# A change to a kernel

A Trainium2 kernel in raw Bass. Each change is traced through the code before it is run; then its result is given, and at the end why.

## The inputs

From the reference program:

~~~python
kernel_name = 'mk_adj_resnorm_d1_adj_r2_ecdd06'
_drawn_inputs = setup_inputs
def setup_inputs(seed: int=0):
    np.random.seed(seed)
    _w = jnp.asarray
    def _rec_inputs():
        import jax
        import jax.numpy as jnp
        _gk = jax.random.key(seed)
        x = 7.22e-05 + 1 * jax.random.normal(jax.random.fold_in(_gk, 1), (4096, 512), jnp.float32)
        _w = (1.0 + jnp.arange(4096, dtype=jnp.float32)) ** (-0.5)
        _w = _w / _w.mean()
        _pij = jnp.clip(0.000488281 * _w[:, None] * _w[None, :], 0.0, 1.0)
        _a = jax.random.uniform(jax.random.fold_in(_gk, 2), (4096, 4096)) < _pij
        _af = _a.astype(jnp.float32)
        adj = _af
        return (x, adj)
    x, adj = _rec_inputs()
    def _L0_gnn_setup():
        import jax, jax.numpy as jnp
        import numpy as np
        N = 4096
        D = 512
        key = jax.random.key(seed)
        ks = jax.random.split(key, 13)
        w_scale = 1.0 / np.sqrt(D)
        inp = {'query': jax.random.normal(ks[0], (N, D), dtype=jnp.float32), 'key': jax.random.normal(ks[1], (N, D), dtype=jnp.float32), 'value': jax.random.normal(ks[2], (N, D), dtype=jnp.float32), 'adj_matrix': jax.random.randint(ks[3], (N, N), 0, 2).astype(jnp.float32), 'Wq': jax.random.normal(ks[4], (D, D), dtype=jnp.float32) * w_scale, 'bq': jax.random.normal(ks[5], (D,), dtype=jnp.float32) * 0.01, 'Wk': jax.random.normal(ks[6], (D, D), dtype=jnp.float32) * w_scale, 'bk': jax.random.normal(ks[7], (D,), dtype=jnp.float32) * 0.01, 'Wv': jax.random.normal(ks[8], (D, D), dtype=jnp.float32) * w_scale, 'bv': jax.random.normal(ks[9], (D,), dtype=jnp.float32) * 0.01, 'Wm': jax.random.normal(ks[10], (D, D), dtype=jnp.float32) * w_scale, 'bm': jax.random.normal(ks[11], (D,), dtype=jnp.float32) * 0.01}
        return inp
    _L0_gnn_all = _L0_gnn_setup()
    _L0_gnn_in = {k: v for k, v in _L0_gnn_all.items() if k in ('key', 'value', 'Wq', 'bq', 'Wk', 'bk', 'Wv', 'bv', 'Wm', 'bm')}
    del _L0_gnn_all
    return {'x': x, 'adj': adj, 'L0_gnn_key': _L0_gnn_in['key'], 'L0_gnn_value': _L0_gnn_in['value'], 'L0_gnn_Wq': _L0_gnn_in['Wq'], 'L0_gnn_bq': _L0_gnn_in['bq'], 'L0_gnn_Wk': _L0_gnn_in['Wk'], 'L0_gnn_bk': _L0_gnn_in['bk'], 'L0_gnn_Wv': _L0_gnn_in['Wv'], 'L0_gnn_bv': _L0_gnn_in['bv'], 'L0_gnn_Wm': _L0_gnn_in['Wm'], 'L0_gnn_bm': _L0_gnn_in['bm']}
def setup_inputs(seed=0):
    import zlib
    import numpy as np
    out = dict(_drawn_inputs(seed))
    spreads = {}
    factors = {'L0_gnn_bq': 61.364, 'L0_gnn_bk': 64.0, 'L0_gnn_bv': 6.99, 'L0_gnn_bm': 6.509}
    for name, (base, spread) in spreads.items():
        noise = np.random.default_rng([zlib.crc32(name.encode()), seed]).standard_normal(out[name].shape)
        drawn = base * np.exp(spread * noise) if base else spread * noise
        out[name] = jnp.asarray(drawn.astype(out[name].dtype))
    for name, factor in factors.items():
        out[name] = (out[name] * factor).astype(out[name].dtype)
    return out
~~~

## The kernel

This version passes the check below. Parts that the changes do not touch are left out, as marked.

~~~python
from contextlib import ExitStack, contextmanager
import concourse.bass as bass
from concourse import mybir
F32 = mybir.dt.float32
BF16 = mybir.dt.bfloat16
I32 = mybir.dt.int32
ALU = mybir.AluOpType
ACT = mybir.ActivationFunctionType
AX_X = mybir.AxisListType.X
P = 128
N = 4096
D = 512
DC = D // P
T = 35
TP = 36
R = 118
ROWS = T * P
QR = 4 * R
NG = 16
GK = N // NG
K4 = GK // P
CH = 2
SLOTS = CH * P
GS = SLOTS // NG
SPC = P // NG
MAXR = -(-GK // GS)
NB = N // 512
QBL = TP // 4
BATCH = (8, 8, 8, 8, 3)
START = (0, 8, 16, 24, 32)
LB = len(BATCH)
BT = max(BATCH)
CELLS = BT * NG
LIST = 32
PASSES = LIST // 8
ROUND_PASSES = GS // 8
SHIFTS = 8
ROOM = SLOTS - 2
KD = 6
VD = 3
AD = 6
XB = 5
YB = 8
VS = 3
QB = 2
AB = 4
AF = R * 16
INV_SCALE = 1.0 / float(N) ** 0.5
MASKED = -1e9
TINY = 1e-5
EPS = 1e-5
C_ID = 0
C_DESC = C_ID + P
C_GRP = C_DESC + GK
C_SEL = C_GRP + P
C_SUMS = C_SEL + BT
C_BIT = C_SUMS + CELLS
C_BA = C_BIT + SHIFTS
C_THR = C_BA + T
C_NEG = C_THR + MAXR
C_EPS = C_NEG + 1
C_B = C_EPS + 1
C_ALL = C_B + 3 * DC
S_BETA = SLOTS - 2
S_REST = SLOTS - 1
def build(nc, adj_tiles, adj_cols, key, valueT, x, xT, wq, wk, wv, wmT, bm, consts, table, out):
    with ExitStack() as ctx:
        def sb(name, shape, dt=F32):
            return ctx.enter_context(nc.sbuf_tensor(name, shape, dt))
        def sem(name):
            return ctx.enter_context(nc.semaphore(name))
        bank = [ctx.enter_context(nc.psum_tensor(f"bank{i}", [P, 512], F32)) for i in range(8)]
# ... lines 73 to 81 left out
        ones = sb("ones", [P, P])
        M = sb("M", [P, DC, D])
# ... lines 84 to 100 left out
        AW = R * K4 * NG
# ... lines 102 to 114 left out
        O = big[:, :].rearrange("p (t d) -> p t d", t=TP)
# ... lines 116 to 127 left out
        probT = sb("probT", [P, 2, CH * R])
# ... lines 129 to 137 left out
        G = y_buf[:, 0:DC, :]
# ... lines 139 to 180 left out
        spare_sb = sem("spare_sb")
# ... lines 182 to 210 left out
        q_ps = sem("q_ps")
        q_sb = sem("q_sb")
        c_sb = sem("c_sb")
        keyT_sb = sem("keyT_sb")
        keyT_adjT_ps = sem("keyT_adjT_ps")
        adjT_sb = sem("adjT_sb")
        score_probT_ps = sem("score_probT_ps")
        prod_sb = sem("prod_sb")
        tiny_sb = sem("tiny_sb")
        max_sb = sem("max_sb")
# ... lines 221 to 225 left out
        probT_sb = sem("probT_sb")
        pv_ps = sem("pv_ps")
        y_sb = sem("y_sb")
# ... lines 229 to 279 left out
        out_tiles = out.rearrange("(t r) d -> t r d", r=P)
        table_blocks = table.rearrange("(b r k) d -> b r k d", k=4, r=P)
        HD = D // 2
        half_bank = (bank[5][0:R, 0:HD], bank[7][0:R, 0:HD])
        key_bank = (bank[0], bank[1])
        FIRST = 19
        TREES = ({0: [FIRST, FIRST + 1]} | {i: [FIRST + i + 1] for i in range(1, 8)}
                 | {i: [FIRST + i] for i in range(9, 13)} | {i: [FIRST + i - 4] for i in range(17, 20)})
        LIST_AT = {2: 5, 3: 13, 4: 21}
        STEPS = 5
        COUNTS = 28
        UNITS = NB * DC
        QUNITS = QBL * DC
        AHEAD = DC + 1
        LAST_QUERY = QUNITS - 1 - AHEAD
        CATCH_UP = LAST_QUERY + 1
        V_SLOT = (0, 1, 2, 0, 1, 2, 0, 1)
        V_USES = [V_SLOT.count(i) for i in range(VS)]
        def one_tile(ap, t):
            return ap[bass.ds(t, 1)].rearrange("a p d -> p (a d)")
        def wait_apart(eng, s, value):
            eng.wait_ge(s, value)
            eng.sem_inc(passed, 1)
        def trees_of(i):
            return [t for t in TREES.get(i, []) if t < T]
        def list_step(i):
            for b, at in LIST_AT.items():
                if at <= i < at + STEPS:
                    return b, i - at
            return None, None
        def sqrt_of(i):
            last = {T - 3: [T - 7, T - 6, T - 5], T - 1: [T - 4, T - 3, T - 2], T: [T - 1]}
            return last[i] if i in last else list(range(i - 6, i - 2)) if i % 4 == 2 and 6 <= i < T - 3 else []
        def finish_of(i):
            if i == T:
                return [T - 2, T - 1]
            if i == T - 3:
                return sqrt_of(i - 2)[2:]
            if i >= T - 2:
                ready = sqrt_of(T - 3)
                return ready[:2] if i == T - 2 else ready[2:] + sqrt_of(i)[:2]
            ahead = [sqrt_of(i - k) for k in range(1, 4)]
            return ahead[0][0:2] if ahead[0] else ahead[1][2:3] if ahead[1] else ahead[2][3:4]
        def values_of(i):
            if i < CATCH_UP:
                return [i - 2] if i >= 2 else []
            return [i - 2, i - 1] if i == CATCH_UP else [i - 1]
        def statistics_of(i):
            if i <= CATCH_UP:
                return [i - 3] if i >= 3 else []
            return [i - 3, i - 2] if i == CATCH_UP + 1 else [i - 2]
        def value_bank(t):
            return bank[7] if t == CATCH_UP - 1 else bank[5]
        def roots_before(i):
            return sum(1 for k in range(i) if sqrt_of(k))
        def scaling_of(t):
            return next(roots_before(i + 1) for i in range(T + 1) if t in sqrt_of(i))
        def scores_of(t):
            return score[:, t % 2 * SLOTS:(t % 2 + 1) * SLOTS]
        def q_unit(i):
            return AHEAD + i if AHEAD + i < QUNITS else None
        def list_bank(b):
            return bank[7] if b < 2 else bank[6]
        def slot_bank(b):
            return bank[2] if b < 2 else bank[6]
        @contextmanager
        def overflow(eng, n=None):
            if n is None:
                eng.wait_ge(rounds_ready, 1)
                n = eng.value_load(rounds_i[0:1, 0:1], min_val=0, max_val=MAXR)
            with eng.If(n > 0):
                eng.wait_ge(again, 1)
                yield n
        block = ctx.enter_context(nc.Block())
        @block.sync
        def _(sp):
            def load_xT(nb):
                sp.wait_ge(q_ps, DC * (nb - 1))
                sp.dma_start(xT_buf[nb % 2], xT[nb]).then_inc(cols_in[nb % 2], 16)
            def load_x(t):
                if t >= XB:
                    sp.wait_ge(y_sb, t - XB + 1)
                sp.dma_start(x_buf[:, t % XB, :], x_tiles[t]).then_inc(x_in[t % XB], 16)
            def store(t):
                sp.wait_ge(fin_sb, t + 1)
                sp.dma_start(out_tiles[t], y_buf[:, t % YB, :]).then_inc(stored[t % YB], 16)
            for e in range(DC):
                sp.dma_start(v_left[:, e, :], wv[e * P:(e + 1) * P, :]).then_inc(weights2_in[e], 16)
            sp.dma_start(cst[:, :], consts).then_inc(cst_in, 16)
            sp.dma_start(bm_row[:, :], bm).then_inc(bm_in, 16)
            sp.dma_start(w_left, wq.rearrange("(e p) d -> p e d", p=P)).then_inc(weights_in, 16)
            sp.dma_start(w_right, wk.rearrange("(e p) d -> p e d", p=P)).then_inc(weights_in, 16)
            for t in range(XB):
                load_x(t)
            for i in range(T + 1):
                for t in finish_of(i - 1):
                    store(t)
                if i % 4 == 0 and i // 4 + 2 < QBL:
                    load_xT(i // 4 + 2)
                if i >= 1 and i + XB - 1 < T:
                    load_x(i + XB - 1)
            store(T - 2)
            sp.wait_ge(last_sb, 1)
            sp.dma_start(out_tiles[T - 1][:, HD:D], y_buf[:, (T - 1) % YB, HD:D]).then_inc(stored[(T - 1) % YB], 16)
            sp.wait_ge(rounds_ready, 1)
            rounds = sp.value_load(rounds_i[0:1, 0:1], min_val=0, max_val=MAXR)
            for i in range(YB):
                sp.wait_ge(stored[i], 16 * (len(range(i, T, YB)) + (i == (T - 1) % YB)))
            sp.sem_inc(again, 1)
            with overflow(sp, rounds) as n:
                with sp.Fori(0, n) as r:
                    with sp.Fori(0, QBL) as nb:
                        wait_apart(sp, g_q_sb, (r * QBL + nb) * DC + 1)
                        sp.dma_start(g_xT, xT[bass.ds(nb, 1)].rearrange("a p d n -> p (a d) n")).then_inc(g_xT_in, 16)
                sp.wait_ge(g_p_all, 2)
                with sp.Fori(0, T) as t:
                    sp.dma_start(y_buf[:, 0, :], one_tile(x_tiles, t)).then_inc(g_x_in, 16)
                    wait_apart(sp, g_fin, t + 1)
                    sp.dma_start(one_tile(out_tiles, t), y_buf[:, 1, :]).then_inc(g_stored, 16)
                    wait_apart(sp, g_stored, t * 16 + 16)
        @block.gpsimd
        def _(pool):
            def load_adj(t):
                if t >= AB:
                    pool.wait_ge(adj_used, t - AB + 1)
                pool.dma_start(adj_buf[t % AB][:, 0:AW], adj_tiles[t]).then_inc(adj_in[t % AB], 16)
# ... lines 406 to 417 left out
            def gather_values(t):
                b = t % VD
                if t >= VD:
                    pool.wait_ge(pv_ps, t - VD + 1)
                for c in range(CH):
                    pool.indirect_dma_start(
                        v_g[:, b, c, :], None, table,
                        bass.IndirectOffsetOnAxis(index[:, t, c:c + 1], 0),
                        bounds_check=N - 1, oob_is_err=False,
                    ).then_inc(v_gathered[b], 16)
# ... lines 428 to 462 left out
            for i in range(3):
                for t in trees_of(i):
                    load_adj(t)
            pool.wait_ge(spare_sb, VD)
            for i in range(VS):
                pool.wait_ge(v_stored[i], 16 * V_USES[i])
            for t in range(VD):
                gather_values(t)
            for i in range(T):
                if i >= 2 and i + VD - 2 < T:
                    gather_values(i + VD - 2)
                for t in trees_of(i + 3):
                    load_adj(t)
                if i + KD < T:
# ... lines 477 to 509 left out
        def _(pe):
            bias = [cst[:, C_B + i * DC:C_B + (i + 1) * DC] for i in range(3)]
            def value_rows(t):
                nb, k = t // DC, t % DC
                if t == 0:
                    pe.wait_ge(prep_sb, DC)
                if k == 0:
                    pe.wait_ge(cols_in[nb % 2], 16 * (nb // 2 + 1))
                if t >= 2:
                    pe.wait_ge(v_sb, t - 1)
                for d in range(DC):
                    mm = nc.tensor.matmul(bank[4 + t % 2][:, :], col_buf[nb % 2][:, d, k * P:(k + 1) * P], G[:, d, :],
                                          start=(d == 0), stop=(d == DC - 1))
                mm.then_inc(v_ps, 1)
            def project(u, ps, first=0, last=DC - 1):
                nb, a = u // DC, u % DC
                if a == 0 and first == 0:
                    pe.wait_ge(cols_in[nb % 2], 16 * ((NB + nb) // 2 + 1))
                n = R * len(range(4 * nb, min(4 * nb + 4, T)))
                for d in range(first, last + 1):
                    mm = nc.tensor.matmul(ps[:, 0:n], M[:, d, a * P:(a + 1) * P], xT_buf[nb % 2][:, d, 0:n],
                                          start=(d == 0), stop=(d == DC - 1))
                if last == DC - 1:
                    mm.then_inc(q_ps, 1)
            def lists(b):
                n = BATCH[b] * NG
                pe.wait_ge(any_sb, START[b] + BATCH[b])
                if b > 2:
                    pe.wait_ge(index_ready, b * (2 * CH))
                for k in range(K4):
                    mm = nc.tensor.matmul(list_bank(b)[0:n, k * P:(k + 1) * P],
                                          any_[:, k, START[b]:START[b] + BATCH[b], :].rearrange("p t g -> p (t g)"),
                                          ident16[:, :], start=True, stop=True)
                mm.then_inc(list_ps, 1)
            def sum_counts(b):
                pe.wait_ge(counted, b + 1)
                n = BATCH[b] * NG
                nc.tensor.matmul(list_bank(b)[0:n, 64:65], sums_mask[0:n, 0:n], cell_count[0:n, b:b + 1],
                                 start=True, stop=True).then_inc(sums_ps, 1)
            def spread_slots(b):
                pe.wait_ge(shifted, (b + 1) * (2 * SHIFTS))
                n, cells = BATCH[b], BATCH[b] * NG
                for c in range(CH):
                    mm = nc.tensor.matmul(slot_bank(b)[:, c * BT:c * BT + n], dense[0][0:cells, c * P:(c + 1) * P],
                                          tile_select[0:cells, 0:n], start=True, stop=True)
                mm.then_inc(spread_ps, 1)
            def keep_clock(n):
                for _ in range(n):
                    nc.tensor.matmul(bank[7][:, 0:P], ones[:, :], ones[:, :], start=True, stop=True)
            pe.wait_ge(filled, 3)
            keep_clock(7)
            for e in range(DC):
                pe.wait_ge(weights2_in[e], 32)
                for a in range(DC):
# ... lines 564 to 603 left out
                    spread_slots(1)
            pe.wait_ge(v_sb, UNITS)
            pe.wait_ge(u_sb, 1)
            for u in range(AHEAD):
                if u == 3:
                    pe.wait_ge(wide_sum_sb, DC)
                    nc.tensor.matmul(bank[6][:, :], sel_rest, rest_sum, start=False, stop=True).then_inc(spare_ps, 1)
                if u >= 2:
                    pe.wait_ge(q_sb, u - 1)
                project(u, bank[4 + u % 2])
            pe.wait_ge(q_sb, AHEAD)
            pe.wait_ge(spare_sb, VD)
            def keys(t):
                pe.wait_ge(key_gathered[t % KD], (t // KD + 1) * (16 * CH))
                if t >= 1:
                    pe.wait_ge(keyT_sb, t * CH)
                for c in range(CH):
                    for a in range(DC):
                        nc.tensor.transpose(key_bank[c][:, a * P:(a + 1) * P], key_g[:, t % KD, c, a * P:(a + 1) * P],
                                            ident)
            def adj_transposes(t):
                pe.wait_ge(adj_gathered[t % AD], (t // AD + 1) * (16 * CH))
                if t >= 1:
                    pe.wait_ge(adjT_sb, t)
                if t == 0:
                    pe.wait_ge(index_ready, 2 * (2 * CH))
                for c in range(CH):
                    mm = nc.tensor.transpose(bank[2][0:R, c * P:(c + 1) * P], adj_g[:, t % AD, c, 0:R], ident)
                mm.then_inc(keyT_adjT_ps, 1)
            def scores(t):
                pe.wait_ge(keyT_sb, (t + 1) * CH)
                pe.wait_ge(q_sb, (t // 4 + 1) * DC)
                if t >= 1:
                    pe.wait_ge(prod_sb, t)
                for a in range(DC):
                    mm = nc.tensor.matmul(bank[3][0:R, 0:SLOTS], qT[:, t // 4 % QB, a, t % 4 * R:(t % 4 + 1) * R],
                                          keyT[:, a, :], start=(a == 0), stop=(a == DC - 1))
                if t == 0:
                    mm.then_inc(score_probT_ps, 1)
            def prob_transposes(t):
                pe.wait_ge(weight_sb, t + 1)
                pe.wait_ge(denom_sb, t + 1)
                if t >= 1:
                    pe.wait_ge(probT_sb, t)
                for c in range(CH):
                    mm = nc.tensor.transpose(bank[4][:, c * R:(c + 1) * R], scores_of(t)[0:R, c * P:(c + 1) * P],
                                             ident[0:R, 0:R])
                mm.then_inc(score_probT_ps, 1)
            def values(t):
                pe.wait_ge(probT_sb, t + 1)
                pe.wait_ge(v_gathered[t % VD], (t // VD + 1) * (16 * CH))
                if t == CATCH_UP - 1:
                    pe.wait_ge(q_sb, QUNITS)
                elif t >= 1:
                    pe.wait_ge(y_sb, t)
                if t < T - 1:
                    for c in range(CH):
                        mm = nc.tensor.matmul(value_bank(t)[0:R, :], probT[:, t % 2, c * R:(c + 1) * R], v_g[:, t % VD, c, :],
                                              start=(c == 0), stop=(c == CH - 1))
                    mm.then_inc(pv_ps, 1)
                    return
                for h in range(2):
                    for c in range(CH):
                        mm = nc.tensor.matmul(half_bank[h], probT[:, t % 2, c * R:(c + 1) * R],
                                              v_g[:, t % VD, c, h * HD:(h + 1) * HD],
                                              start=(c == 0), stop=(c == CH - 1))
                    mm.then_inc(pv_ps, 1)
            keys(0)
            adj_transposes(0)
            scores(0)
            for i in range(T + 1):
                b, step = list_step(i)
                if i + 1 < T:
                    keys(i + 1)
                    adj_transposes(i + 1)
                if values_of(i):
                    values(values_of(i)[0])
                u = q_unit(i)
                if u is not None:
                    pe.wait_ge(q_sb, u)
                    if i == 0:
                        pe.wait_ge(bits_sb, 2 * 2)
                    project(u, bank[7], 0, 1)
                if i + 1 < T:
                    scores(i + 1)
                if i == CATCH_UP:
                    values(i - 1)
                if step == 0:
                    lists(b)
                if step == 1:
# ... lines 694 to 699 left out
                        mm = nc.tensor.matmul(bank[6][0:1, k * P:k * P + CELLS], lead[:, k:k + 1], ident[0:CELLS, 0:CELLS],
                                              start=True, stop=True)
                    mm.then_inc(lead_ps, 1)
                if i == T - 1:
                    keep_clock(4)
                if i < T:
                    prob_transposes(i)
                if i == T - 1:
                    keep_clock(1)
                if u is not None:
                    project(u, bank[7], 2, 3)
            with overflow(pe) as n:
                pe.sem_inc(g_pv_ps, 1)
                with pe.Fori(0, n) as r:
                    for b in range(LB):
                        for c in range(CH):
                            wait_apart(pe, g_spread_sb, r * (LB * CH) + (b * CH + c + 1))
                            n = BATCH[b]
                            nc.tensor.matmul(bank[6][:, (b * CH + c) * BT:(b * CH + c) * BT + n], g_spread[0:n * NG, c, :],
                                             tile_select[0:n * NG, 0:n], start=True, stop=True).then_inc(g_spread_ps, 1)
                    wait_apart(pe, g_index, r * (2 * CH * LB) + 2 * CH * LB)
                    with pe.Fori(0, QBL) as nb:
# ... lines 722 to 764 left out
        def _(act):
            def load_cols(j):
                if j < NB:
                    act.dma_start(col_buf[j % 2], valueT[j]).then_inc(cols_in[j % 2], 16)
                else:
                    act.dma_start(xT_buf[j % 2], xT[j - NB]).then_inc(cols_in[j % 2], 16)
# ... lines 771 to 783 left out
            def add_values(nb, d):
                act.wait_ge(cols_in[nb % 2], 16 * (nb // 2 + 1))
                if nb + d:
                    act.wait_ge(vsum_part, nb * DC + d)
                nc.scalar.activation(v_spare, col_buf[nb % 2][:, d, :], ACT.Copy,
                                     accum_out=v_part[:, nb, d:d + 1]).then_inc(vsum_part, 1)
# ... lines 790 to 810 left out
                    nc.scalar.activation(w_row[:, :], bank[0][:, :], ACT.Identity, scale=INV_SCALE).then_inc(prep_sb, 1)
            def copy_q(u, ps):
                nb, a = u // DC, u % DC
                act.wait_ge(q_ps, u + 1)
                if u == 0:
                    act.wait_ge(u_sb, 1)
                if u in (0, DC):
                    act.wait_ge(v_stored[2 if u == 0 else 0], 16 * V_USES[2 if u == 0 else 0])
                if nb >= QB:
                    act.wait_ge(score_probT_ps, (nb - QB + 1) * 4)
                n = R * len(range(4 * nb, min(4 * nb + 4, T)))
                nc.scalar.activation(qT[:, nb % QB, a, 0:n], ps[:, 0:n], ACT.Identity, bias=u_col[:, a:a + 1]
                                     ).then_inc(q_sb, 1)
            for u in range(AHEAD):
                copy_q(u, bank[4 + u % 2])
                if u == 2:
                    act.wait_ge(spare_ps, 1)
                    act.wait_ge(gather_zeroed, 1)
                    for b in range(VD):
                        nc.scalar.activation(v_g[96:P, b, CH - 1, :], bank[6][96:P, :], ACT.Copy).then_inc(spare_sb, 1)
            def copy_keys(t):
                if t >= 1:
                    act.wait_ge(score_probT_ps, t)
                act.wait_ge(keyT_adjT_ps, t + 1)
                for c in range(CH):
                    nc.scalar.activation(keyT[:, :, c * P:(c + 1) * P],
                                         key_bank[c][:, :].rearrange("p (a k) -> p a k", a=DC), ACT.Copy
                                         ).then_inc(keyT_sb, 1)
            def copy_adj(t):
                act.wait_ge(keyT_adjT_ps, t + 1)
                if t >= 1:
                    act.wait_ge(prod_sb, t)
                nc.scalar.activation(adjT[0:R, :], bank[2][0:R, 0:SLOTS], ACT.Copy).then_inc(adjT_sb, 1)
            def sizes(t):
                act.wait_ge(prod_sb, t + 1)
                nc.scalar.activation(size[0:R, :], scores_of(t)[0:R, :], ACT.Abs).then_inc(abs_sb, 1)
            def exps(t):
                p = t % 2
                act.wait_ge(new_max_sb, t + 1)
                if t >= 2:
                    act.wait_ge(denom_sb, t - 1)
                s = scores_of(t)[0:R, :]
                nc.scalar.activation(s, s, ACT.Exp, bias=new_max[0:R, p:p + 1], accum_out=p_sum[0:R, p:p + 1]).then_inc(exp_sb, 1)
            def copy_prob(t):
                act.wait_ge(score_probT_ps, t + 2)
                if t >= 2:
                    act.wait_ge(pv_ps, t - 1)
                nc.scalar.activation(probT[:, t % 2, :], bank[4][:, 0:CH * R], ACT.Copy).then_inc(probT_sb, 1)
            def roots(i, ts):
                a, b = ts[0], ts[-1] + 1
                act.wait_ge(mean_sb, b)
                nc.scalar.activation(std[0:R, a:b], mean_var[0:R, a:b, 1], ACT.Ln, bias=cst[0:R, C_EPS:C_EPS + 1]
                                     ).then_inc(log_sb, 1)
                act.wait_ge(log_sb, roots_before(i) + 1)
                nc.scalar.activation(std[0:R, a:b], std[0:R, a:b], ACT.Exp, scale=-0.5).then_inc(std_sb, 1)
            def finish_half(t):
                y = y_buf[0:R, t % YB, 0:HD]
                act.wait_ge(shift_sb, scaling_of(t))
                nc.scalar.activation(y, y, ACT.Identity, bias=shift[0:R, t:t + 1], scale=rstd[0:R, t:t + 1]
                                     ).then_inc(fin_sb, 1)
                act.wait_ge(fin_sb, T)
                act.dma_start(out_tiles[t][:, 0:HD], y_buf[:, t % YB, 0:HD]).then_inc(stored[t % YB], 16)
            def finish(t):
                act.wait_ge(shift_sb, scaling_of(t))
                nc.scalar.activation(y_buf[0:R, t % YB, :], y_buf[0:R, t % YB, :], ACT.Identity, bias=shift[0:R, t:t + 1],
                                     scale=rstd[0:R, t:t + 1]).then_inc(fin_sb, 1)
            copy_keys(0)
            copy_adj(0)
            for i in range(T + 1):
                late = finish_of(i)
                if i <= LAST_QUERY:
                    copy_keys(i + 1)
                if i < T:
                    sizes(i)
                    if i == T - 1:
                        finish(late.pop(0))
                    if LAST_QUERY < i < T - 1:
                        copy_keys(i + 1)
                    exps(i)
                if i + 1 < T:
                    copy_adj(i + 1)
                if i < T - 1 and sqrt_of(i):
                    roots(i, sqrt_of(i))
                if i < T:
                    copy_prob(i)
                u = q_unit(i)
                if u is not None:
                    copy_q(u, bank[7])
                if i >= T - 1:
                    roots(i, sqrt_of(i))
                for t in late:
                    if t < T - 1:
                        finish(t)
# ... lines 904 to 939 left out
        def _(dve):
# ... lines 941 to 987 left out
            def cells_of(b):
                return slice(0, BATCH[b] * NG)
            def number(b):
                c = cells_of(b)
                dve.wait_ge(list_ps, b + 1)
                nc.vector.scalar_tensor_tensor(left[c, b, :], list_bank(b)[c, 0:GK], 0.0, descending[c, :],
                                               ALU.is_gt, ALU.mult).then_inc(left_sb, 1)
            def count(b):
                c = cells_of(b)
                dve.wait_ge(left_sb, b + 1)
                if b >= 1:
                    dve.wait_ge(spread_ps, b)
                    dve.wait_ge(took, b * (2 * PASSES))
                nc.vector.tensor_scalar(lw[c, :], left[c, b, :], 0.0, 0.0, ALU.is_gt, ALU.add,
                                        accum_out=cell_count[c, b:b + 1]).then_inc(counted, 1)
                for k in range(2):
                    nc.vector.memset(dense[k][c, :], 0.0).then_inc(cleared, 1)
                dve.wait_ge(counted, b + 1)
                dve.wait_ge(cleared, 2 * (b + 1))
# ... lines 1007 to 1031 left out
            def shift_lists(b, first, last):
                c = cells_of(b)
                dve.wait_ge(took, (b + 1) * (2 * PASSES))
                for k in range(first, last):
                    by = 1 << k
                    wide = min(LIST + by - 1, ROOM)
                    low, high = dense[k % 2], dense[(k + 1) % 2]
                    moved = min(wide, ROOM - by)
                    if k:
                        dve.wait_ge(shifted, b * (2 * SHIFTS) + 2 * k)
                    nc.vector.tensor_scalar(high[c, 0:wide], low[c, 0:wide], no_bit[c, k:k + 1], None, ALU.mult
                                            ).then_inc(shifted, 1)
                    dve.wait_ge(shifted, b * (2 * SHIFTS) + 2 * k + 1)
                    nc.vector.scalar_tensor_tensor(high[c, by:by + moved], low[c, 0:moved], bit[c, k:k + 1],
                                                   high[c, by:by + moved], ALU.mult, ALU.add).then_inc(shifted, 1)
# ... lines 1047 to 1056 left out
            def lead_cells():
                dve.wait_ge(counted, LB)
                dve.wait_ge(need_sb, LB)
                nc.vector.tensor_reduce(lead[:, 0:1], cell_count[:, :], AX_X, ALU.max).then_inc(lead_sb, 1)
                nc.vector.tensor_reduce(lead[:, 1:2], cell_need[:, :], AX_X, ALU.max).then_inc(lead_sb, 1)
# ... lines 1062 to 1077 left out
            def key_bias(t):
                dve.wait_ge(x_in[t % XB], 16 * (t // XB + 1))
                if t >= 1:
                    dve.wait_ge(c_sb, t)
                nc.vector.tensor_tensor_reduce(c_prod[0:R, :], x_buf[0:R, t % XB, :], w_row[0:R, :], 1.0, kappa[0:R, 0:1],
                                               ALU.mult, ALU.add, accum_out=c_cols[0:R, t:t + 1]).then_inc(c_sb, 1)
            def bias_columns():
                dve.wait_ge(prep_ps, 2 * DC + 3)
                nc.vector.tensor_scalar(u_col[:, :], bank[1][:, 0:DC], INV_SCALE, None, ALU.mult).then_inc(u_sb, 1)
# ... lines 1087 to 1125 left out
            key_bias(0)
            def soften(t):
                p = t % 2
                dve.wait_ge(score_probT_ps, t + 1)
                dve.wait_ge(adjT_sb, t + 1)
                dve.wait_ge(c_sb, t + 1)
                s = scores_of(t)[0:R, :]
                nc.vector.scalar_tensor_tensor(s, bank[3][0:R, 0:SLOTS], c_cols[0:R, t:t + 1], adjT[0:R, :],
                                               ALU.add, ALU.mult).then_inc(prod_sb, 1)
                if t < T - 1:
                    key_bias(t + 1)
                dve.wait_ge(abs_sb, t + 1)
                nc.vector.tensor_scalar(size[0:R, :], size[0:R, :], TINY, MASKED, ALU.is_lt, ALU.mult).then_inc(tiny_sb, 1)
                dve.wait_ge(tiny_sb, t + 1)
                nc.vector.tensor_tensor_reduce(s, s, size[0:R, :], 1.0, 2 * MASKED, ALU.add, ALU.max,
                                               accum_out=chunk_max[0:R, p:p + 1]).then_inc(max_sb, 1)
                dve.wait_ge(max_sb, t + 1)
                nc.vector.tensor_scalar(new_max[0:R, p:p + 1], chunk_max[0:R, p:p + 1], -1.0, -MASKED, ALU.mult, ALU.min
                                        ).then_inc(new_max_sb, 1)
            def weigh(t):
                p = t % 2
                s = scores_of(t)[0:R, :]
                rest, total = s[:, S_REST:S_REST + 1], s[:, S_BETA:S_BETA + 1]
                dve.wait_ge(exp_sb, t + 1)
                nc.vector.tensor_scalar(s[:, 0:S_BETA], s[:, 0:S_BETA], rest, None, ALU.subtract
                                        ).then_inc(weight_sb, 1)
                nc.vector.scalar_tensor_tensor(total, rest, float(N - SLOTS), p_sum[0:R, p:p + 1], ALU.mult, ALU.add
                                               ).then_inc(denom_sb, 1)
                dve.wait_ge(denom_sb, t + 1)
                nc.vector.reciprocal(r_denom[0:R, t:t + 1], total).then_inc(r_denom_sb, 1)
            def add_x(t):
                y = y_buf[0:R, t % YB, :]
                dve.wait_ge(pv_ps, t + 1)
                if t == DC:
                    dve.wait_ge(v_stored[1], 16 * V_USES[1])
                if t >= YB:
                    dve.wait_ge(stored[t % YB], 16 * (t // YB))
                dve.wait_ge(r_denom_sb, t + 1)
                if t < T - 1:
                    nc.vector.scalar_tensor_tensor(y, value_bank(t)[0:R, :], r_denom[0:R, t:t + 1], x_buf[0:R, t % XB, :],
                                                   ALU.mult, ALU.add).then_inc(y_sb, 1)
            def statistics(t):
                y = y_buf[0:R, t % YB, :]
                dve.wait_ge(y_sb, t + 1)
                if t >= 1:
                    dve.wait_ge(mean_sb, t)
                nc.vector.bn_stats(stats[0:R, :], y).then_inc(stats_sb, 1)
                dve.wait_ge(stats_sb, t + 1)
                nc.vector.bn_aggr(mean_var[0:R, t, :], stats[0:R, :]).then_inc(mean_sb, 1)
# ... lines 1175 to 1186 left out
            def scales(i, ts):
                a, b = ts[0], ts[-1] + 1
                n = roots_before(i)
                near, step = std[0:R, a:b], shift[0:R, a:b]
                dve.wait_ge(std_sb, n + 1)
                nc.vector.scalar_tensor_tensor(step, mean_var[0:R, a:b, 1], EPS, near, ALU.add, ALU.mult).then_inc(newton_sb, 1)
                dve.wait_ge(newton_sb, 2 * n + 1)
                nc.vector.scalar_tensor_tensor(step, step, -0.5, near, ALU.mult, ALU.mult).then_inc(newton_sb, 1)
                dve.wait_ge(newton_sb, 2 * n + 2)
                nc.vector.scalar_tensor_tensor(rstd[0:R, a:b], step, 1.5, near, ALU.add, ALU.mult).then_inc(rstd_sb, 1)
                dve.wait_ge(rstd_sb, n + 1)
                nc.vector.scalar_tensor_tensor(shift[0:R, a:b], mean_var[0:R, a:b, 0], -1.0, rstd[0:R, a:b], ALU.mult, ALU.mult
                                               ).then_inc(shift_sb, 1)
            for i in range(T + 1):
                b, step = list_step(i)
                if i < T:
                    soften(i)
                if i < T:
                    for t in statistics_of(i):
                        statistics(t)
                    weigh(i)
                for t in values_of(i):
                    add_x(t)
                if i == T - 1:
                    statistics(i - 1)
                if i == T:
# ... lines 1213 to 1226 left out
                    shift_lists(b, 0, 4)
                if step == 3:
                    shift_lists(b, 4, SHIFTS)
                if sqrt_of(i):
                    scales(i, sqrt_of(i))
                if i == T:
                    y = y_buf[0:R, (T - 1) % YB, HD:D]
# ... lines 1234 to 1344 left out
def tile_rows():
    rows, load = [[] for _ in range(T)], [0.0] * T
    for i in range(N):
        t = min((t for t in range(T) if len(rows[t]) < R), key=lambda t: load[t])
        rows[t].append(i)
        load[t] += (1.0 + i) ** -0.5
    return rows
# ... lines 1352 to 1386 left out
def kernel(x, adj, L0_gnn_key, L0_gnn_value, L0_gnn_Wq, L0_gnn_bq, L0_gnn_Wk, L0_gnn_bk, L0_gnn_Wv, L0_gnn_bv,
# ... lines 1388 to 1396 left out
    args = {n: nc.dram_tensor(n, a.shape, mybir.dt.from_np(a.dtype), kind="ExternalInput").ap()
            for n, a in arrays.items()}
    out = nc.dram_tensor("out", (ROWS, D), F32, kind="ExternalOutput").ap()
    table = nc.dram_tensor("table", (N, D), F32).ap()
# ... lines 1401 to 1408 left out
~~~

## The check

Each version is built for the chip and then run in the instruction-level simulator with its race detector on. The run must end, and the outputs must be finite and agree with the reference within bounds. A version can fail by a data race, a semaphore race, a deadlock, NaN or inf, wrong values, a read of memory that it has not written, or a refusal by the build. The simulator fills memory that was never written with NaN and refuses most reads of bytes that still belong to an earlier tile.

## Change 1, to the kernel above

~~~diff
--- before.py
+++ after.py
@@ -214,7 +214,8 @@
         keyT_sb = sem("keyT_sb")
         keyT_adjT_ps = sem("keyT_adjT_ps")
         adjT_sb = sem("adjT_sb")
-        score_probT_ps = sem("score_probT_ps")
+        score_ps = sem("score_ps")
+        probT_ps = sem("probT_ps")
         prod_sb = sem("prod_sb")
         tiny_sb = sem("tiny_sb")
         max_sb = sem("max_sb")
@@ -280,7 +281,8 @@
         out_tiles = out.rearrange("(t r) d -> t r d", r=P)
         table_blocks = table.rearrange("(b r k) d -> b r k d", k=4, r=P)
         HD = D // 2
-        half_bank = (bank[5][0:R, 0:HD], bank[7][0:R, 0:HD])
+        half_bank = (bank[0][0:R, 0:HD], bank[1][0:R, 0:HD])
+        prob_ps = bank[2][:, SLOTS:SLOTS + CH * R]
         key_bank = (bank[0], bank[1])
         FIRST = 19
         TREES = ({0: [FIRST, FIRST + 1]} | {i: [FIRST + i + 1] for i in range(1, 8)}
@@ -292,7 +294,7 @@
         QUNITS = QBL * DC
         AHEAD = DC + 1
         LAST_QUERY = QUNITS - 1 - AHEAD
-        CATCH_UP = LAST_QUERY + 1
+        CATCH_UP = T - 2
         V_SLOT = (0, 1, 2, 0, 1, 2, 0, 1)
         V_USES = [V_SLOT.count(i) for i in range(VS)]
         def one_tile(ap, t):
@@ -308,26 +310,21 @@
                     return b, i - at
             return None, None
         def sqrt_of(i):
-            last = {T - 3: [T - 7, T - 6, T - 5], T - 1: [T - 4, T - 3, T - 2], T: [T - 1]}
-            return last[i] if i in last else list(range(i - 6, i - 2)) if i % 4 == 2 and 6 <= i < T - 3 else []
+            last = {T - 2: [T - 7, T - 6, T - 5], T - 1: [T - 4, T - 3, T - 2], T: [T - 1]}
+            return last[i] if i in last else list(range(i - 6, i - 2)) if i % 4 == 2 and 6 <= i < T - 2 else []
         def finish_of(i):
             if i == T:
-                return [T - 2, T - 1]
-            if i == T - 3:
-                return sqrt_of(i - 2)[2:]
-            if i >= T - 2:
-                ready = sqrt_of(T - 3)
-                return ready[:2] if i == T - 2 else ready[2:] + sqrt_of(i)[:2]
+                return sqrt_of(T - 1) + sqrt_of(T)
+            if i == T - 1:
+                return sqrt_of(T - 2)
             ahead = [sqrt_of(i - k) for k in range(1, 4)]
             return ahead[0][0:2] if ahead[0] else ahead[1][2:3] if ahead[1] else ahead[2][3:4]
         def values_of(i):
             if i < CATCH_UP:
                 return [i - 2] if i >= 2 else []
             return [i - 2, i - 1] if i == CATCH_UP else [i - 1]
-        def statistics_of(i):
-            if i <= CATCH_UP:
-                return [i - 3] if i >= 3 else []
-            return [i - 3, i - 2] if i == CATCH_UP + 1 else [i - 2]
+        def query_bank(u):
+            return bank[7] if (u - AHEAD) % 2 == 0 else bank[4]
         def value_bank(t):
             return bank[7] if t == CATCH_UP - 1 else bank[5]
         def roots_before(i):
@@ -336,6 +333,11 @@
             return next(roots_before(i + 1) for i in range(T + 1) if t in sqrt_of(i))
         def scores_of(t):
             return score[:, t % 2 * SLOTS:(t % 2 + 1) * SLOTS]
+        def wait_units(eng, n):
+            if n <= AHEAD + 1:
+                eng.wait_ge(q_ps, n)
+            else:
+                eng.wait_ge(probT_ps, n - AHEAD - 1)
         def q_unit(i):
             return AHEAD + i if AHEAD + i < QUNITS else None
         def list_bank(b):
@@ -354,7 +356,7 @@
         @block.sync
         def _(sp):
             def load_xT(nb):
-                sp.wait_ge(q_ps, DC * (nb - 1))
+                wait_units(sp, DC * (nb - 1))
                 sp.dma_start(xT_buf[nb % 2], xT[nb]).then_inc(cols_in[nb % 2], 16)
             def load_x(t):
                 if t >= XB:
@@ -378,7 +380,8 @@
                     load_xT(i // 4 + 2)
                 if i >= 1 and i + XB - 1 < T:
                     load_x(i + XB - 1)
-            store(T - 2)
+            for t in finish_of(T)[:-1]:
+                store(t)
             sp.wait_ge(last_sb, 1)
             sp.dma_start(out_tiles[T - 1][:, HD:D], y_buf[:, (T - 1) % YB, HD:D]).then_inc(stored[(T - 1) % YB], 16)
             sp.wait_ge(rounds_ready, 1)
@@ -469,8 +472,8 @@
             for t in range(VD):
                 gather_values(t)
             for i in range(T):
-                if i >= 2 and i + VD - 2 < T:
-                    gather_values(i + VD - 2)
+                if i >= VD:
+                    gather_values(i)
                 for t in trees_of(i + 3):
                     load_adj(t)
                 if i + KD < T:
@@ -521,15 +524,15 @@
                     mm = nc.tensor.matmul(bank[4 + t % 2][:, :], col_buf[nb % 2][:, d, k * P:(k + 1) * P], G[:, d, :],
                                           start=(d == 0), stop=(d == DC - 1))
                 mm.then_inc(v_ps, 1)
-            def project(u, ps, first=0, last=DC - 1):
+            def project(u, ps):
                 nb, a = u // DC, u % DC
-                if a == 0 and first == 0:
+                if a == 0:
                     pe.wait_ge(cols_in[nb % 2], 16 * ((NB + nb) // 2 + 1))
                 n = R * len(range(4 * nb, min(4 * nb + 4, T)))
-                for d in range(first, last + 1):
+                for d in range(DC):
                     mm = nc.tensor.matmul(ps[:, 0:n], M[:, d, a * P:(a + 1) * P], xT_buf[nb % 2][:, d, 0:n],
                                           start=(d == 0), stop=(d == DC - 1))
-                if last == DC - 1:
+                if u <= AHEAD:
                     mm.then_inc(q_ps, 1)
             def lists(b):
                 n = BATCH[b] * NG
@@ -553,11 +556,11 @@
                     mm = nc.tensor.matmul(slot_bank(b)[:, c * BT:c * BT + n], dense[0][0:cells, c * P:(c + 1) * P],
                                           tile_select[0:cells, 0:n], start=True, stop=True)
                 mm.then_inc(spread_ps, 1)
-            def keep_clock(n):
+            def keep_clock(n, ps):
                 for _ in range(n):
-                    nc.tensor.matmul(bank[7][:, 0:P], ones[:, :], ones[:, :], start=True, stop=True)
+                    nc.tensor.matmul(ps[:, 0:P], ones[:, :], ones[:, :], start=True, stop=True)
             pe.wait_ge(filled, 3)
-            keep_clock(7)
+            keep_clock(7, bank[7])
             for e in range(DC):
                 pe.wait_ge(weights2_in[e], 32)
                 for a in range(DC):
@@ -604,15 +607,13 @@
                     spread_slots(1)
             pe.wait_ge(v_sb, UNITS)
             pe.wait_ge(u_sb, 1)
-            for u in range(AHEAD):
+            def front_unit(u):
                 if u == 3:
                     pe.wait_ge(wide_sum_sb, DC)
                     nc.tensor.matmul(bank[6][:, :], sel_rest, rest_sum, start=False, stop=True).then_inc(spare_ps, 1)
                 if u >= 2:
                     pe.wait_ge(q_sb, u - 1)
                 project(u, bank[4 + u % 2])
-            pe.wait_ge(q_sb, AHEAD)
-            pe.wait_ge(spare_sb, VD)
             def keys(t):
                 pe.wait_ge(key_gathered[t % KD], (t // KD + 1) * (16 * CH))
                 if t >= 1:
@@ -638,23 +639,24 @@
                 for a in range(DC):
                     mm = nc.tensor.matmul(bank[3][0:R, 0:SLOTS], qT[:, t // 4 % QB, a, t % 4 * R:(t % 4 + 1) * R],
                                           keyT[:, a, :], start=(a == 0), stop=(a == DC - 1))
-                if t == 0:
-                    mm.then_inc(score_probT_ps, 1)
+                mm.then_inc(score_ps, 1)
             def prob_transposes(t):
                 pe.wait_ge(weight_sb, t + 1)
                 pe.wait_ge(denom_sb, t + 1)
                 if t >= 1:
                     pe.wait_ge(probT_sb, t)
                 for c in range(CH):
-                    mm = nc.tensor.transpose(bank[4][:, c * R:(c + 1) * R], scores_of(t)[0:R, c * P:(c + 1) * P],
+                    mm = nc.tensor.transpose(prob_ps[:, c * R:(c + 1) * R], scores_of(t)[0:R, c * P:(c + 1) * P],
                                              ident[0:R, 0:R])
-                mm.then_inc(score_probT_ps, 1)
+                mm.then_inc(probT_ps, 1)
             def values(t):
                 pe.wait_ge(probT_sb, t + 1)
                 pe.wait_ge(v_gathered[t % VD], (t // VD + 1) * (16 * CH))
                 if t == CATCH_UP - 1:
                     pe.wait_ge(q_sb, QUNITS)
-                elif t >= 1:
+                elif t == CATCH_UP:
+                    pe.wait_ge(y_sb, t - 1)
+                elif 1 <= t < T - 1:
                     pe.wait_ge(y_sb, t)
                 if t < T - 1:
                     for c in range(CH):
@@ -668,26 +670,25 @@
                                               v_g[:, t % VD, c, h * HD:(h + 1) * HD],
                                               start=(c == 0), stop=(c == CH - 1))
                     mm.then_inc(pv_ps, 1)
+            for u in range(AHEAD - 1):
+                front_unit(u)
+            pe.wait_ge(spare_sb, VD)
             keys(0)
             adj_transposes(0)
-            scores(0)
+            front_unit(AHEAD - 1)
             for i in range(T + 1):
                 b, step = list_step(i)
+                if i < T:
+                    scores(i)
                 if i + 1 < T:
                     keys(i + 1)
                     adj_transposes(i + 1)
-                if values_of(i):
-                    values(values_of(i)[0])
                 u = q_unit(i)
                 if u is not None:
-                    pe.wait_ge(q_sb, u)
+                    pe.wait_ge(q_sb, u - 1)
                     if i == 0:
                         pe.wait_ge(bits_sb, 2 * 2)
-                    project(u, bank[7], 0, 1)
-                if i + 1 < T:
-                    scores(i + 1)
-                if i == CATCH_UP:
-                    values(i - 1)
+                    project(u, query_bank(u))
                 if step == 0:
                     lists(b)
                 if step == 1:
@@ -700,14 +701,14 @@
                         mm = nc.tensor.matmul(bank[6][0:1, k * P:k * P + CELLS], lead[:, k:k + 1], ident[0:CELLS, 0:CELLS],
                                               start=True, stop=True)
                     mm.then_inc(lead_ps, 1)
-                if i == T - 1:
-                    keep_clock(4)
-                if i < T:
-                    prob_transposes(i)
-                if i == T - 1:
-                    keep_clock(1)
-                if u is not None:
-                    project(u, bank[7], 2, 3)
+                if i == T:
+                    keep_clock(4, bank[4])
+                if i >= 1:
+                    prob_transposes(i - 1)
+                if i == T:
+                    keep_clock(1, bank[4])
+                for t in values_of(i):
+                    values(t)
             with overflow(pe) as n:
                 pe.sem_inc(g_pv_ps, 1)
                 with pe.Fori(0, n) as r:
@@ -811,17 +812,17 @@
                     nc.scalar.activation(w_row[:, :], bank[0][:, :], ACT.Identity, scale=INV_SCALE).then_inc(prep_sb, 1)
             def copy_q(u, ps):
                 nb, a = u // DC, u % DC
-                act.wait_ge(q_ps, u + 1)
+                wait_units(act, u + 1)
                 if u == 0:
                     act.wait_ge(u_sb, 1)
                 if u in (0, DC):
                     act.wait_ge(v_stored[2 if u == 0 else 0], 16 * V_USES[2 if u == 0 else 0])
                 if nb >= QB:
-                    act.wait_ge(score_probT_ps, (nb - QB + 1) * 4)
+                    act.wait_ge(score_ps, (nb - QB + 1) * 4)
                 n = R * len(range(4 * nb, min(4 * nb + 4, T)))
                 nc.scalar.activation(qT[:, nb % QB, a, 0:n], ps[:, 0:n], ACT.Identity, bias=u_col[:, a:a + 1]
                                      ).then_inc(q_sb, 1)
-            for u in range(AHEAD):
+            def front_copy(u):
                 copy_q(u, bank[4 + u % 2])
                 if u == 2:
                     act.wait_ge(spare_ps, 1)
@@ -830,7 +831,7 @@
                         nc.scalar.activation(v_g[96:P, b, CH - 1, :], bank[6][96:P, :], ACT.Copy).then_inc(spare_sb, 1)
             def copy_keys(t):
                 if t >= 1:
-                    act.wait_ge(score_probT_ps, t)
+                    act.wait_ge(score_ps, t)
                 act.wait_ge(keyT_adjT_ps, t + 1)
                 for c in range(CH):
                     nc.scalar.activation(keyT[:, :, c * P:(c + 1) * P],
@@ -852,10 +853,10 @@
                 s = scores_of(t)[0:R, :]
                 nc.scalar.activation(s, s, ACT.Exp, bias=new_max[0:R, p:p + 1], accum_out=p_sum[0:R, p:p + 1]).then_inc(exp_sb, 1)
             def copy_prob(t):
-                act.wait_ge(score_probT_ps, t + 2)
+                act.wait_ge(probT_ps, t + 1)
                 if t >= 2:
                     act.wait_ge(pv_ps, t - 1)
-                nc.scalar.activation(probT[:, t % 2, :], bank[4][:, 0:CH * R], ACT.Copy).then_inc(probT_sb, 1)
+                nc.scalar.activation(probT[:, t % 2, :], prob_ps, ACT.Copy).then_inc(probT_sb, 1)
             def roots(i, ts):
                 a, b = ts[0], ts[-1] + 1
                 act.wait_ge(mean_sb, b)
@@ -874,30 +875,37 @@
                 act.wait_ge(shift_sb, scaling_of(t))
                 nc.scalar.activation(y_buf[0:R, t % YB, :], y_buf[0:R, t % YB, :], ACT.Identity, bias=shift[0:R, t:t + 1],
                                      scale=rstd[0:R, t:t + 1]).then_inc(fin_sb, 1)
+            for u in range(AHEAD - 1):
+                front_copy(u)
             copy_keys(0)
             copy_adj(0)
+            front_copy(AHEAD - 1)
             for i in range(T + 1):
                 late = finish_of(i)
-                if i <= LAST_QUERY:
-                    copy_keys(i + 1)
+                if i == T - 1:
+                    copy_prob(i - 1)
                 if i < T:
                     sizes(i)
+                    if i + 1 < T:
+                        copy_keys(i + 1)
                     if i == T - 1:
                         finish(late.pop(0))
-                    if LAST_QUERY < i < T - 1:
-                        copy_keys(i + 1)
                     exps(i)
                 if i + 1 < T:
                     copy_adj(i + 1)
                 if i < T - 1 and sqrt_of(i):
                     roots(i, sqrt_of(i))
-                if i < T:
-                    copy_prob(i)
+                if 1 <= i != T - 1:
+                    copy_prob(i - 1)
                 u = q_unit(i)
                 if u is not None:
-                    copy_q(u, bank[7])
-                if i >= T - 1:
-                    roots(i, sqrt_of(i))
+                    copy_q(u, query_bank(u))
+                if i == T:
+                    roots(T - 1, sqrt_of(T - 1))
+                    for t in late[:2]:
+                        finish(t)
+                    roots(T, sqrt_of(T))
+                    late = late[2:]
                 for t in late:
                     if t < T - 1:
                         finish(t)
@@ -1126,7 +1134,9 @@
             key_bias(0)
             def soften(t):
                 p = t % 2
-                dve.wait_ge(score_probT_ps, t + 1)
+                dve.wait_ge(score_ps, t + 1)
+                if t >= 2:
+                    dve.wait_ge(probT_ps, t - 1)
                 dve.wait_ge(adjT_sb, t + 1)
                 dve.wait_ge(c_sb, t + 1)
                 s = scores_of(t)[0:R, :]
@@ -1134,6 +1144,8 @@
                                                ALU.add, ALU.mult).then_inc(prod_sb, 1)
                 if t < T - 1:
                     key_bias(t + 1)
+                if t == T - 1:
+                    statistics(t - 3)
                 dve.wait_ge(abs_sb, t + 1)
                 nc.vector.tensor_scalar(size[0:R, :], size[0:R, :], TINY, MASKED, ALU.is_lt, ALU.mult).then_inc(tiny_sb, 1)
                 dve.wait_ge(tiny_sb, t + 1)
@@ -1201,12 +1213,12 @@
                 b, step = list_step(i)
                 if i < T:
                     soften(i)
-                if i < T:
-                    for t in statistics_of(i):
-                        statistics(t)
+                    if i >= 3:
+                        statistics(i - 3 if i < T - 1 else i - 2)
                     weigh(i)
-                for t in values_of(i):
-                    add_x(t)
+                if i >= CATCH_UP:
+                    for t in values_of(i)[:2]:
+                        add_x(t)
                 if i == T - 1:
                     statistics(i - 1)
                 if i == T:
@@ -1227,6 +1239,8 @@
                     shift_lists(b, 0, 4)
                 if step == 3:
                     shift_lists(b, 4, SHIFTS)
+                if 2 <= i < CATCH_UP:
+                    add_x(i - 2)
                 if sqrt_of(i):
                     scales(i, sqrt_of(i))
                 if i == T:
~~~

### Trace

1. Hunks in order.
- `score_probT_ps` splits into `score_ps` and `probT_ps`.
- `half_bank` moves to banks 0 and 1. `prob_ps` is `bank[2]` columns 256 to 491.
- `CATCH_UP` goes from 31 to 33. `sqrt_of` and `finish_of` are regrouped, `statistics_of` is gone, and `query_bank` alternates banks 7 and 4.
- `wait_units` replaces late `q_ps` waits.
- SP: new `load_xT` wait and final stores. Pool: `gather_values(i)` for i >= 3.
- PE: `project` is whole, `keep_clock` takes a bank, `front_unit` appears, and the loop becomes scores(i), keys and adj of i+1, project, prob_transposes(i-1), values.
- ACT: `copy_prob(i-1)`, `front_copy`, and the tail order change.
- DVE: `soften` waits on `probT_ps`, and statistics and `add_x` move.

2. Constants: T=35, QUNITS=36, AHEAD=5. `prob_ps` has 236 columns and ends at 492, inside the 512 of one bank. PE writes it with fp32 transposes and ACT reads it, so the operands are legal. SLOTS=256, so it shares no bytes with `bank[2][0:R, 0:256]`.

3. Does `wait_units` prove that a projection is finished? Units 0 to 5 increment `q_ps`, and n <= 6 waits for it. For u=7 at i=2, n=8 waits for `probT_ps` >= 2. That is prob_transposes(1), issued after project(7) in the same PE trip. For u=35 at i=30 the wait is 30, from prob_transposes(29). The Trainium skill's TensorE page says matmuls complete in program order, so the value proves it. `load_xT(3)` waits for n=8, the same value, which covers units 4 to 7. `load_xT(8)` waits for n=28, that is 22, from prob_transposes(21) at i=22; unit 27 was projected in that trip.

4. Query banks: units 4, 5, 6 use banks 4, 7, 4. `pe.wait_ge(q_sb, u - 1)` for u=6 is 5, so copy_q(4) is done. Bank 5 held unit 3. The wait of 4 at i=0 orders its read before values(0) at i=2. qT slot reuse at u=8 waits for `score_ps` >= 4, and scores(3) precedes project(8) in trip 3.

5. Could the front hang? PE runs units 0 to 3, and the bank 6 matmul in front of unit 3 needs `q_sb` only up to 1. front_copy(2) gets `spare_ps` from it and raises `spare_sb`. Then come keys(0), adj(0) and unit 4, which waits for `q_sb` >= 3. ACT does copy_keys(0), copy_adj(0), copy_q(4). No cycle appears.

6. Middle trip i=10. scores(10) needs copy_keys(10) from ACT trip 9, `prod_sb` 10 and `q_sb` 12 (unit 11 was projected at i=6). prob_transposes(9) needs `weight_sb` 10 from DVE trip 9 and `probT_sb` 9 from ACT trip 9. values(8) needs `probT_sb` 9 and `y_sb` 8, from add_x(7) in DVE trip 9. add_x(8) follows in trip 10. soften(10) waits for `probT_ps` >= 9, so prob_transposes(8) has read the score half that it overwrites. copy_prob(9) waits for `pv_ps` >= 8, that is values(7), the last reader of that probT half. All close.

7. Value gathers: 0, 1, 2 in front, then 3 to 34 in the loop. gather_values(3) waits for `pv_ps` >= 1, from values(0) at i=2. Nothing is skipped.

8. Tail. values: 31 and 32 at i=33, 33 at i=34, 34 at i=35. values(32) takes bank 7 after `q_sb` 36; values(33) takes bank 5 after `y_sb` 32. Half banks 0 and 1 follow `probT_sb` 35, and ACT has executed copy_keys(34) before that copy. `keep_clock` in bank 4 comes after the `q_sb` 36 wait of values(32). Statistics run 30 (i=33), 31 (inside soften(34)), 32, 33. Each `mean_sb` wait matches.

9. Root groups: i=30 takes 24 to 27, i=33 takes 28 to 30, i=34 takes 31 to 33, i=35 takes 34. Finishes keep that order, so store(t)'s wait `fin_sb` >= t+1 is sound. ACT does roots(34) in trip 35 after copy_prob(34), whose PE source needs only weigh(34). DVE issues that before scales(34), so it cannot block. add_x(33) needs store(25), and finish(25) is at i=31.

10. Question: do the two users of bank 2 keep apart? At i=10 PE issues adj_transposes(11), raising `keyT_adjT_ps` to 12, then project(15), then prob_transposes(9) into columns 256 to 491. ACT's copy_adj(11) reads `bank[2][0:R, 0:SLOTS]` after `keyT_adjT_ps` >= 12 and `prod_sb` >= 11. The PE waits for prob_transposes(9) are `weight_sb` 10, `denom_sb` 10 and `probT_sb` 9, all produced in trip 9. None requires `adjT_sb` 12, and copy_adj(11) does not wait for `probT_ps` 10. The two are unordered.

11. The opposite pair: copy_prob(9) reads bank 2 near the end of ACT trip 10. PE meanwhile may run values(8) and scores(11), then adj_transposes(12), which waits for `adjT_sb` >= 12. That is copy_adj(11), which precedes copy_prob(9) on ACT. scores(11) waits for `keyT_sb` 24, `q_sb` 12 and `prod_sb` 11. values(8) waits for `probT_sb` 9, not 10. Thus PE may write bank 2 while ACT reads it; `probT_sb` 10 is first required by prob_transposes(10), later in trip 11.

12. Do disjoint columns excuse this? The Trainium skill's PSUM page says that a TensorE write and a ScalarE read in one bank and quadrant at once collide even at different columns. Both use quadrants 0 to 3: 118 rows on the adjacency side, 128 partitions for prob. Before the change prob lived in bank 4, so this exposure is new. Bytes and values would otherwise stay right, because neither tensor accumulates across the other.

13. Unseen: gather_adj, gather_keys, index_slots, last_statistics and the overflow body. They are left open. A left-out call of one-argument `keep_clock` cannot be judged.

14. Forecast: semaphore counts, buffer reuse and the tail close. The fault found is the unordered sharing of bank 2 between PE writes and ACT reads, on nearly every trip. A data race of the PSUM bank kind is the likeliest first failure. The doubt is whether the detector works by bank or by bytes; by bytes the version would pass.

Verdict before the run: it fails with a data race (chance of passing: 42 in 100).

### Result

The version failed with a data race.

~~~text
PsumBankConflict: PSUM bank conflict (core 0): Activation READ(bank2) and the earlier PE WRITE(bank2) both use PSUM bank 2, partitions 0-31, and nothing orders them: the earlier instruction is PE instruction #253 and engine Activation is only synchronized with PE instructions through #247.
Prior Instruction I-1621 :  PE Matmult out=[dt.float32@bank2_set+374:[[512, 128], [1, 118]]] in=[dt.float32@cst_set:[[721, 118], [1, 118]], dt.float32@score_set+128:[[512, 118], [1, 128]]] start_tensor_calc=True stop_tensor_calc=True is_transpose=True tile_size=(128, 128) tile_position=(0, 0)  update:S[probT_ps]++1
Current Instruction I-3403 : ACT Activation wait:S[prod_sb]>=2 out=[dt.float32@adjT_set:[[256, 118], [1, 256]]] in=[dt.float32@bank2_set:[[512, 118], [1, 256]], 0, 1, 0] func=ActivationFunctionType.Copy  update:S[adjT_sb]++1
~~~

## Trying a fix

Steps 10 and 11 found it. The PE write I-1621, at `bank2` offset 374, is prob_transposes(0) with c=1; the ACT read I-3403, with `prod_sb` >= 2, is copy_adj(2). A repair orders both pairs; waits on PE keep the new bank layout.

~~~diff
--- before.py
+++ after.py
@@ -627,4 +627,6 @@
                 if t >= 1:
                     pe.wait_ge(adjT_sb, t)
+                if t >= 3:
+                    pe.wait_ge(probT_sb, t - 2)
                 if t == 0:
                     pe.wait_ge(index_ready, 2 * (2 * CH))
@@ -644,4 +646,5 @@
                 pe.wait_ge(weight_sb, t + 1)
                 pe.wait_ge(denom_sb, t + 1)
+                pe.wait_ge(adjT_sb, min(t + 3, T))
                 if t >= 1:
                     pe.wait_ge(probT_sb, t)
~~~

prob_transposes(i-1) now follows copy_adj(i+1), which needs only soften(i) and PE work issued earlier in trip i. adj_transposes(i+1) follows copy_prob(i-2), which ACT reaches in trip i-1. The cap at T fits the 35 increments of `adjT_sb`. No cycle appears, the tail included, where copy_adj(34) lies in trip 33. What remains is a second fault in the left-out lines or the reordered tail, hidden so far by this early stop in trip 1. Chance of passing: 82 in 100.

The patched version passed the check.

The run confirms that the two waits remove the message and bring no deadlock or later fault; no run tested either wait alone, and the patched version was not run on a chip. The patch cures the fault and keeps the change whole, giving up the overlap of prob_transposes(i-1) with copy_adj(i+1) and that of adj_transposes(i+1) with copy_prob(i-2). The argument on copy_adj(i+1) passes over exps(i), which comes first on ACT and waits for `denom_sb` from weigh(i-2); weigh(i-2) stands before soften(i) on DVE, so no cycle follows from it.

## Why change 1 failed

The rule that decides is the one in the Trainium skill's PSUM page: two engines may not access one bank and quadrant at once, even at disjoint columns. In the passing kernel prob was in bank 4, so its transposes and copy_prob never met the adjacency traffic of bank 2. A chip would be harmed too whenever the accesses overlap: that page reports an error status and mostly wrong data for the reader.

The trace in hindsight. The forecast was right, and step 10 decided it. Step 9 is false where it says the PE source of copy_prob(34) "needs only weigh(34)": `prob_transposes(34)` also waits for `probT_sb` >= 34. That wait is met by copy_prob(33), earlier on ACT, so its conclusion stands. The result settles the doubt in step 14: for two engines in one PSUM bank the checker judges by bank and partitions, not by bytes. The reverse pair of step 11 is not in the message; in the patched version `pe.wait_ge(probT_sb, t - 2)` orders it. Step 13 left the unprinted lines open; they are the same in the patched version, so no fault in them, such as a left-out one-argument call of `keep_clock`, fails the check there.

To carry over. When a change moves a PSUM result into free columns of a bank already in use, check that waits order every access of one tenant against every access of the other on another engine, in both directions and reads against reads included, wherever the two touch the same 32-partition quadrant, although no byte is shared.
